# A change to a kernel

A Trainium2 kernel in Tile for eight cores. Each change is traced through the code before it is run; then its result is given, and at the end why.

## The inputs

From the reference program:

~~~python
kernel_name = 'mk_macaron_d1_jaxref_r8_ae5849'
~~~

The reference program's inputs, by name, type and shape, before any split over the cores:

~~~text
L0_attn_x: bfloat16 [1, 2048, 128]
L0_attn_Wqkv: bfloat16 [128, 384]
L0_attn_Wproj: bfloat16 [128, 128]
L0_ffn_Wqkv: bfloat16 [6, 128, 3072]
L0_ffn_q_scale: bfloat16 [6, 64]
L0_ffn_k_scale: bfloat16 [6, 64]
L0_ffn_Wo: bfloat16 [6, 1024, 128]
L0_ffn_ln_g: bfloat16 [6, 128]
L0_ffn_ln_b: bfloat16 [6, 128]
L0_ffn_W1: bfloat16 [6, 128, 682]
L0_ffn_b1: bfloat16 [6, 682]
L0_ffn_W2: bfloat16 [6, 341, 128]
L0_ffn_b2: bfloat16 [6, 128]
~~~

## The kernel

This version passes the check below. Lines that stand in the diff are not repeated here, as marked.

~~~python
import numpy as np
import ml_dtypes
import concourse.bass as bass
import concourse.tile as tile
from concourse import mybir
F32 = mybir.dt.float32
BF = mybir.dt.bfloat16
OP = mybir.AluOpType
AF = mybir.ActivationFunctionType
AX = mybir.AxisListType.X
DEPTH = 6
HALF = 341
NEG = -30000.0
SHARD = ("core_a", "core_b", "hbm")
def input_shard_spec():
    return {
        "L0_attn_x": (None, SHARD, None),
        "L0_ffn_Wo": (None, SHARD, None),
    }
def _constants():
    p = np.arange(128)
    c = {}
    c["ident"] = np.eye(128)
# ... lines 24 to 38 stand in the diff
            w = t + 2 * hf
            lsel[32 * w : 32 * w + 32, t, 64 * hf : 64 * hf + 64] = 1
    c["lsel"] = lsel.reshape(128, -1)
# ... lines 42 to 52 stand in the diff
    ls[64:, 1] = 1
    c["sums"] = ls
    sub = np.zeros((128, 4, 128))
    for j in range(4):
        sub[32 * j, j, :64] = -1
        sub[32 * j + 1, j, 64:] = -1
    c["sub"] = sub.reshape(128, -1)
    offs, cols, n = {}, [], 0
    for key, v in c.items():
        offs[key] = (n, n + v.shape[1])
# ... lines 63 to 69 stand in the diff
    for r in range(8):
        tt = 256 * r + np.arange(256)
        fr = tt[None, :] * inv_freq[:, None]
# ... lines 73 to 85 stand in the diff
    xx = np.arange(3968) - 1920
    caust = np.where(p[:, None] <= xx[None, :], 0.0, NEG)
    return const, offs, percore, caus.astype(ml_dtypes.bfloat16), caust.astype(ml_dtypes.bfloat16)
def kernel(tc, ins, outs):
    nc = tc.nc
    const_np, offs, percore_np, caus_np, caust_np = _constants()
    d_const = nc.inline_tensor(const_np)
    d_core = nc.inline_tensor(percore_np)
    d_caus = nc.inline_tensor(caus_np)
    d_caust = nc.inline_tensor(caust_np)
    pid = nc.partition_id()
    x_in = ins["L0_attn_x"]
    Wqkv, Wo = ins["L0_ffn_Wqkv"], ins["L0_ffn_Wo"]
    out = outs[0]
    import contextlib
    with contextlib.ExitStack() as es:
# ... lines 102 to 112 stand in the diff
        def C(name, n=None):
# ... lines 114 to 124 stand in the diff
        nc.scalar.dma_start(out=qrow[6:12, :], in_=ins["L0_ffn_k_scale"][:, :])
        lnrow = cst.tile([12, 128], BF, name="lnrow")
        nc.scalar.dma_start(out=lnrow[0:6, :], in_=ins["L0_ffn_ln_g"][:, :])
        nc.scalar.dma_start(out=lnrow[6:12, :], in_=ins["L0_ffn_ln_b"][:, :])
        b2row = cst.tile([DEPTH, 128], BF, name="b2row")
        nc.scalar.dma_start(out=b2row[:], in_=ins["L0_ffn_b2"][:, :])
        b1r = cst.tile([DEPTH, 2, 342], BF, name="b1r")
        nc.gpsimd.memset(b1r[:], 0.0)
        nc.scalar.dma_start(out=b1r[:, :, 0:HALF], in_=ins["L0_ffn_b1"].rearrange("l (n h) -> l n h", n=2))
        wvwo = wk.tile([128, 2176], BF, name="wvwo", tag="wqkraw", bufs=2)
        wv = wvwo[:, 0:768].rearrange("p (l d) -> p l d", l=DEPTH)
        wo = wvwo[:, 768:1536].rearrange("p (l d) -> p l d", l=DEPTH)
        nc.gpsimd.dma_start(out=wv, in_=Wqkv[:, :, bass.ds(pid * 128 + 2048, 128)].rearrange("l c d -> c l d"))
        nc.scalar.dma_start(out=wo, in_=Wo.rearrange("l d c -> d l c"))
        wqk, wqkraw, w1p, w2 = [], [], [], []
        for l in range(DEPTH):
            a = wk.tile([128, 2176], BF, name="wqkraw", bufs=2)
            nc.sync.dma_start(out=a[:, 0:2048], in_=Wqkv[l, :, 0:2048])
            wqkraw.append(a)
            wqk.append(cst.tile([128, 2, 4, 2, 4, 32], BF, name=f"wqk{l}"))
            b = cst.tile([128, 2, 342], BF, name=f"w1p{l}")
            nc.vector.memset(b[:, :, HALF:342], 0.0)
            nc.sync.dma_start(out=b[:, :, 0:HALF], in_=ins["L0_ffn_W1"][l, :, :].rearrange("c (n h) -> c n h", n=2))
            w1p.append(b)
            d = cst.tile([114, 3, 128], BF, name=f"w2_{l}")
            nc.sync.dma_start(out=d[:, 0:2, :], in_=ins["L0_ffn_W2"][l, 0:228, :].rearrange("(j p) c -> p j c", p=114))
            nc.sync.dma_start(out=d[0:113, 2, :], in_=ins["L0_ffn_W2"][l, 228:341, :])
            w2.append(d)
        wattn = cst.tile([128, 384], BF, name="wattn")
        nc.sync.dma_start(out=wattn[:], in_=ins["L0_attn_Wqkv"][:, :])
        wproj = cst.tile([128, 128], BF, name="wproj")
# ... lines 156 to 169 stand in the diff
        xgn = cst.tile([128, 8, 2, 128], BF, name="xgn")
        og = cst.tile([128, 8, 2, 128], BF, name="og")
        xs1 = [cst.tile([128, 290], BF, name=f"xs1_{i}") for i in range(2)]
        xs2 = [cst.tile([128, 258], BF, name=f"xs2_{i}") for i in range(2)]
        for i in range(2):
# ... lines 175 to 181 stand in the diff
            sem = next(sem_iter)
            cc.remote_dma_broadcast_einops(dst_ap, src, remote_sem=sem, repeat=pat)
            cc.wait_inc(sem, 16, acquire=[dst_tile[:]])
        for l in range(DEPTH):
            tp = ps.tile([128, 512], BF, name="tp", tag="sm")
            T.transpose(tp[:, 0:128], wv[:, l, :], ident)
            wvt = wk.tile([128, 128], BF, name="wvt")
            V.tensor_copy(wvt[:], tp[:, 0:128])
            mine = wk.tile([128, 2, 128], BF, name="wvo_mine", bufs=3)
            for h in range(2):
                pv = ps.tile([128, 512], F32, name="pv", tag="sm")
                T.matmul(pv[:, 0:128], lhsT=wvt[64 * h : 64 * h + 64, :], rhs=wo[64 * h : 64 * h + 64, l, :], start=True, stop=True)
                V.tensor_copy(mine[:, h, :], pv[:, 0:128])
            bcast(wvo[l][:], wvo[l], mine[:].rearrange("p h c -> p (h c)"))
        tabs = [cst.tile([128, 8, 256], BF, name=f"tab{l}") for l in range(DEPTH)]
        tq = ps.tile([128, 512], BF, name="tq", tag="sm")
        T.transpose(tq[0:64, 0:12], qrow[:], ident[0:12, 0:12])
        T.transpose(tq[:, 16:28], lnrow[:], ident[0:12, 0:12])
        qst = cst.tile([64, 12], BF, name="qst")
# ... lines 201 to 208 stand in the diff
            V.tensor_copy(
                sel4[:, p_, :, :],
                ident[0:64, 32 * p_ : 32 * p_ + 32].unsqueeze(1).broadcast_to([64, 4, 32]),
            )
            T.matmul(qrep[:, 12 * p_ : 12 * p_ + 12], lhsT=sel4[:, p_, :, :].rearrange("k r f -> k (r f)"), rhs=qst[:], start=True, stop=True)
        qsc = cst.tile([128, 2, 12], F32, name="qsc")
        V.tensor_copy(qsc[:].rearrange("p a b -> p (a b)"), qrep[:, 0:24])
        def prep_layer(l):
            e = V if l == 0 else G
            t = tabs[l]
            raw = wqkraw[l][:, 0:2048].rearrange("c (q g r p f) -> c q g r p f", q=2, g=4, r=4, p=2)
# ... lines 220 to 233 stand in the diff
                T.transpose(wt[:, 128 * j : 128 * j + 128], wattn[:, 128 * j : 128 * j + 128], ident)
            wts = cst.tile([128, 384], BF, name="wts")
            V.tensor_copy(wts[:], wt[:, 0:384])
            gp = ps.tile([128, 512], F32, name="gp", tag="sm")
            T.matmul(gp[:, 0:128], lhsT=wts[:, 0:128], rhs=wts[:, 128:256], start=True, stop=True)
            T.matmul(gp[:, 128:256], lhsT=wts[:, 256:384], rhs=wproj[:], start=True, stop=True)
            gq = cst.tile([128, 128], BF, name="gq")
            wvp = cst.tile([128, 128], BF, name="wvp")
            V.tensor_scalar(gq[:], gp[:, 0:128], 128.0**-0.5, None, OP.mult)
            V.tensor_copy(wvp[:], gp[:, 128:256])
            return gq, wvp
        def onehot(l):
            return ident[0:DEPTH, l : l + 1].broadcast_to([DEPTH, 128])
        def layernorm(src_bf, dst, n=128, gain=None):
            xc = ps.tile([128, 512], F32, name="xc", tag="sm")
            T.matmul(xc[:, 0:n], lhsT=C("center"), rhs=src_bf, start=True, stop=True)
            sq = wk.tile([128, 128], BF, name="lnsq")
            S.activation(sq[:, 0:n], xc[:, 0:n], AF.Square)
            T.matmul(xc[:, 256 : 256 + n], lhsT=C("mean"), rhs=sq[:, 0:n], start=True, stop=True)
            lnv = wk.tile([128, 128], F32, name="lnv")
            S.activation(lnv[:, 0:n], xc[:, 256 : 256 + n], AF.Ln, bias=eps[:, 0:1])
            rstd = wk.tile([128, 128], F32, name="rstd")
            S.activation(rstd[:, 0:n], lnv[:, 0:n], AF.Exp, scale=-0.5)
            if gain is None:
                V.tensor_tensor(dst, xc[:, 0:n], rstd[:, 0:n], OP.mult)
            else:
                V.scalar_tensor_tensor(dst, xc[:, 0:n], gain, rstd[:, 0:n], OP.mult, OP.mult)
        def write_shift(dst, x, off, c):
            o = off + 128 * c
            V.tensor_copy(dst[0:64, o : o + 128], x[0:64, :])
            G.tensor_copy(dst[64:128, o + 1 : o + 129], x[64:128, :])
# ... lines 265 to 370 stand in the diff
                                            )
                nm = wk.tile([128, 8], BF, name="nm")
                V.tensor_reduce(nm[:].rearrange("p (b n) -> p b n", b=2), ss[:, :, 0:256].rearrange("p b (n k) -> p b n k", n=4), AX, OP.max, negate=True)
                dm = wk.tile([128, 8, 32], BF, name="dm")
                G.tensor_tensor(dm[:], C("i32").unsqueeze(1).broadcast_to([128, 8, 32]), nm[:].unsqueeze(2).broadcast_to([128, 8, 32]), OP.mult)
                for b in range(2):
                    for t in range(2):
                        o = 256 + 128 * t
                        T.matmul(ss[:, b, o : o + 128], lhsT=C("lsel", 2)[:, t, :], rhs=dm[:, 4 * b : 4 * b + 4, :].rearrange("p n i -> p (n i)"), start=False, stop=False, skip_group_check=True)
                pe = wk.tile([128, 2, 256], BF, name="pe")
                S.activation(pe[:], ss[:, :, 256:512], AF.Exp)
                lp = ps.tile([128, 512], F32, name="lp", tag="sm")
                for j in range(4):
                    b, t = j // 2, j % 2
                    T.matmul(lp[32 * j : 32 * j + 32, 0:128], lhsT=C("sums"), rhs=pe[:, b, 128 * t : 128 * t + 128], start=True, stop=True, tile_position=(0, 32 * j))
                lnl = wk.tile([128, 128], BF, name="lnl")
                S.activation(lnl[:], lp[:, 0:128], AF.Ln)
                for j in range(4):
# ... lines 389 to 437 stand in the diff
            gate, xns = {}, {}
            for c in (1, 0):
                xn = wk.tile([128, 128], BF, name="xn")
                layernorm(xs[:, 128 * c : 128 * c + 128], xn[:], gain=lnc[:, l : l + 1])
                xns[c] = xn
            hps = {}
            for c in (1, 0):
                hp = ps2.tile([128, 2, 512], F32, name="hp", tag="ss")
# ... lines 446 to 452 stand in the diff
                gate[c] = wk.tile([114, 384], BF, name="gl")
            with tc.manual_schedule(engines={mybir.EngineType.Activation}):
                for c in (1, 0):
                    S.activation(gate[c][:], hps[c][0:114, 1, 0:384], AF.Gelu)
                S.preload_act_table_set("natural_log_exp_and_others")
            for c in (1, 0):
                hh = wk.tile([114, 3, 128], BF, name="hh")
                V.tensor_tensor(hh[:].rearrange("p j t -> p (j t)"), hps[c][0:114, 0, 0:384], gate[c][:], OP.mult)
                po = ps.tile([128, 512], F32, name="pf", tag="sm")
                for j in range(3):
                    n = 114 if j < 2 else 113
                    T.matmul(po[:, 0:128], lhsT=w2[l][0:n, j, :], rhs=hh[0:n, j, :], start=(j == 0), stop=False)
                T.matmul(po[:, 0:128], lhsT=b2row[:], rhs=onehot(l), start=False, stop=True)
                V.tensor_tensor(x_stack[c][:], po[:, 0:128], x_stack[c][:], OP.add)
                if not last:
                    write_shift(xs1[(i + 1) % 2], x_stack[c], 32, c)
        def ln_plain(dst, c):
            xb = wk.tile([128, 128], BF, name="xb")
            G.tensor_copy(xb[:], x_res[c][:])
            layernorm(xb[:], dst)
        def stack(s):
            for c in (1, 0):
                ln_plain(x_stack[c][:], c)
                write_shift(xs1[(s * DEPTH) % 2], x_stack[c], 32, c)
            for l in range(DEPTH):
                if s == 0 and l + 1 < DEPTH:
                    prep_layer(l + 1)
                i = s * DEPTH + l
                attention(i, l, xs1[i % 2])
                ffn(i, l, l == DEPTH - 1)
            for c in (1, 0):
                V.scalar_tensor_tensor(x_res[c][:], x_stack[c][:], 0.5, x_res[c][:], OP.mult, OP.add)
        xt0 = ps.tile([128, 512], BF, name="xt0", tag="sm")
        for c in range(2):
            T.transpose(xt0[:, 128 * c : 128 * c + 128], x0n[:, c, :], ident)
# ... lines 488 to 512 stand in the diff
        for t in range(2):
            mx = wk.tile([128, 2], F32, name="mx")
            for j in range(2):
                sp = ps2.tile([128, 2, 512], F32, name="sp", tag="ss")
                for b in range(2):
                    k0 = 512 * (2 * j + b)
                    T.matmul(sp[:, b, :], lhsT=ident, rhs=caus[:, k0 + 128 - 128 * t : k0 + 640 - 128 * t], start=True, stop=False)
                    T.matmul(sp[:, b, :], lhsT=qm[:, 128 * t : 128 * t + 128], rhs=xgf[:, k0 : k0 + 512], start=False, stop=True)
                V.tensor_reduce(mx[:, j : j + 1], sp[:].rearrange("p b k -> p (b k)"), AX, OP.max)
            nmx = wk.tile([128, 1], F32, name="nmx")
            V.tensor_reduce(nmx[:], mx[:], AX, OP.max, negate=True)
            dm = wk.tile([128, 128], BF, name="dmm")
            V.tensor_scalar(dm[:], ident, nmx[:, 0:1], None, OP.mult)
            dms.append(dm)
        acc = ps.tile([128, 512], F32, name="acc", tag="sm")
        lacc = ps.tile([128, 512], F32, name="lacc", tag="sm")
        for kq in range(4):
            st = ps2.tile([128, 2, 512], F32, name="st", tag="ss")
            for j in range(4):
                kt = 4 * kq + j
                dst = st[:, j // 2, 256 * (j % 2) : 256 * (j % 2) + 256]
                o = 1920 - 128 * kt
                T.matmul(dst, lhsT=ident, rhs=caust[:, o : o + 256], start=True, stop=False, skip_group_check=True)
                T.matmul(dst, lhsT=xgf[:, 128 * kt : 128 * kt + 128], rhs=qm[:], start=False, stop=False, skip_group_check=True)
                for t in range(2):
                    T.matmul(dst[:, 128 * t : 128 * t + 128], lhsT=ones_bf, rhs=dms[t][:], start=False, stop=True, skip_group_check=True)
            pm = wk3.tile([128, 4, 256], BF, name="pm", tag="ysb")
            S.activation(pm[:].rearrange("p k q -> p (k q)"), st[:].rearrange("p b q -> p (b q)"), AF.Exp)
            for j in range(4):
# ... lines 542 to 565 stand in the diff
            out=out.rearrange("o (r t p) c -> p (o r t) c", r=8, p=128),
            in_=og[:].rearrange("p r t c -> p (r t) c"),
        )
~~~

## The check

Each version is built for the chip and then run in the instruction-level simulator with its race detector on. The run must end, and the outputs must be finite and agree with the reference within bounds. A version can fail by a data race, a semaphore race, a deadlock, NaN or inf, wrong values, a read of memory that it has not written, or a refusal by the build. The simulator fills memory that was never written with NaN and refuses most reads of bytes that still belong to an earlier tile. Tile gives a tile its slot at its first write; tiles of one tag take their slots in the order in which the code first writes them, while other ready work may be reordered; a deadlock over slots is found when the kernel is built. The race detector takes semaphore waits and drains, with what follows from them, as order. Queue order serves between TensorE's matmuls and transposes, except in the row-tile case below; on another engine it does not order a compute instruction's write after an earlier compute instruction's read, whatever the distance. It also counts as data races, when nothing orders them, two engines on one PSUM bank and 32-partition quadrant, reads included; two matmuls from different row tiles of one tiling mode into one bank and quadrant; and two Pool instructions in which different Q7 cores both read or both write the same 16 partitions, the cores being counted from each operand's start partition. A wait on an engine's compute instruction covers its earlier compute instructions. Most reads of SBUF or PSUM bytes last written under another tensor's name are refused, padding included.

## Change 1, to the kernel above

~~~diff
--- before.py
+++ after.py
@@ -24,15 +24,7 @@
     c["center"] = np.eye(128) - 1.0 / 128
     c["mean"] = np.full((128, 128), 1.0 / 128)
     c["ones"] = np.ones((128, 128))
-    seln = np.zeros((128, 4, 16))
-    selb = np.zeros((128, 4, 128))
-    for qk in range(2):
-        for g in range(2):
-            for r in range(4):
-                seln[32 * r : 32 * r + 32, qk * 2 + g, qk * 8 + g * 4 + r] = 1
-                selb[qk * 8 + g * 4 + r, qk * 2 + g, 32 * r : 32 * r + 32] = 1
-    c["seln"] = seln.reshape(128, -1)
-    c["selb"] = selb.reshape(128, -1)
+    c["headsum"] = (p[:, None] // 32 == p[None, :] // 32).astype(float)
     lsel = np.zeros((128, 2, 128))
     for t in range(2):
         for hf in range(2):
@@ -42,11 +34,12 @@
     c["i32"] = (p[:, None] % 32 == np.arange(32)[None, :]).astype(float)
     t = p % 32
     k = np.arange(64)
-    c["masks"] = np.where((k[None] >= t[:, None]) & (k[None] <= t[:, None] + 32), 0.0, NEG)
+    masks = {}
+    masks["masks"] = np.where((k[None] >= t[:, None]) & (k[None] <= t[:, None] + 32), 0.0, NEG)
     i = np.arange(32)
     kk = p % 64
     mt = np.where((kk[:, None] >= i[None]) & (kk[:, None] <= i[None] + 32), 0.0, NEG)
-    c["maskt"] = np.concatenate([mt, mt], 1)
+    masks["maskt"] = mt
     ls = np.zeros((128, 32))
     ls[:64, :] = 1
     ls[:64, 1] = 0
@@ -63,7 +56,7 @@
         n += v.shape[1]
         cols.append(v)
     const = np.concatenate(cols, 1).astype(ml_dtypes.bfloat16)
-    percore = np.zeros((8, 128, 1024 + 96))
+    percore = np.zeros((8, 128, 1024 + 512))
     half = np.arange(0, 64, 2, dtype=np.float64)
     inv_freq = 1.0 / 10000.0 ** (half / 64)
     base = (half + 0.4 * 64) / (1.4 * 64)
@@ -73,13 +66,21 @@
         z = base[:, None] ** ((tt[None, :] - 1024) / 16.0)
         four = np.stack([np.cos(fr) * z, np.sin(fr) * z, np.cos(fr) / z, np.sin(fr) / z], 1)
         percore[r, :, :1024] = np.tile(four.reshape(32, 1024), (4, 1))
-        ms = c["masks"].copy()
-        m0 = c["maskt"][:, :32].copy()
-        if r == 0:
-            ms[:32, :32] = NEG
-            m0[:32] = NEG
-        percore[r, :, 1024:1088] = ms
-        percore[r, :, 1088:1120] = m0
+        full = np.zeros((128, 512))
+        for g in range(2):
+            for ch in range(2):
+                for_s = masks["masks"].copy()
+                for_t = masks["maskt"].copy()
+                if r == 0 and ch == 0:
+                    for_s[:32, :32] = NEG
+                full[:, (2 * g + ch) * 64 : (2 * g + ch) * 64 + 64] = for_s
+                for t2 in range(2):
+                    m = for_t.copy()
+                    if r == 0 and ch == 0 and t2 == 0:
+                        m[:32] = NEG
+                    o = 256 + 128 * t2 + (2 * g + ch) * 32
+                    full[:, o : o + 32] = m
+        percore[r, :, 1024:1536] = full
     percore = percore.reshape(8 * 128, -1).astype(ml_dtypes.bfloat16)
     y = np.arange(3968) - 1920
     caus = np.where(y[None, :] <= p[:, None], 0.0, NEG)
@@ -102,11 +103,11 @@
         ec = es.enter_context
         cst = ec(tc.sbuf_pool(name="cst", bufs=1))
         wk = ec(tc.sbuf_pool(name="wk", bufs=2))
-        wk3 = ec(tc.sbuf_pool(name="wk3", bufs=3))
+        wk3 = ec(tc.sbuf_pool(name="wk3", bufs=4))
         ps = ec(tc.psum_pool(name="ps", bufs=4))
         ps2 = ec(tc.psum_pool(name="ps2", bufs=2))
         V, S, G, T = nc.vector, nc.scalar, nc.gpsimd, nc.tensor
-        x0n = cst.tile([128, 2, 128], BF, name="x0n")
+        x0n = wk.tile([128, 2, 128], BF, name="x0n", tag="io", bufs=3)
         nc.sync.dma_start(out=x0n[:], in_=x_in.rearrange("o (t p) c -> p (o t) c", p=128))
         const = cst.tile(list(const_np.shape), BF, name="const")
         nc.sync.dma_start(out=const[:], in_=d_const[:, :])
@@ -114,11 +115,10 @@
             a, b = offs[name]
             v = const[:, a:b]
             return v if n is None else v.rearrange("p (n m) -> p n m", n=n)
-        core = cst.tile([128, 1120], BF, name="core")
+        core = cst.tile([128, 1536], BF, name="core")
         nc.sync.dma_start(out=core[:], in_=d_core[bass.ds(pid * 128, 128), :])
         btab = core[:, 0:1024].rearrange("p (n t) -> p n t", n=4)
-        mask_s0 = core[:, 1024:1088]
-        mask_t0 = core[:, 1088:1120]
+        mask = core[:, 1024:1536]
         ident = C("ident")
         qrow = cst.tile([12, 64], BF, name="qrow")
         nc.scalar.dma_start(out=qrow[0:6, :], in_=ins["L0_ffn_q_scale"][:, :])
@@ -156,14 +156,16 @@
         nc.sync.dma_start(out=wproj[:], in_=ins["L0_attn_Wproj"][:, :])
         eps = cst.tile([128, 1], F32, name="eps")
         G.memset(eps[:], 1e-5)
+        tiny = cst.tile([128, 1], F32, name="tiny")
+        G.memset(tiny[:], 1e-30)
         ones_bf = C("ones")
         NL = 2 * DEPTH
         rx = [cst.tile([128, 9, 34], BF, name=f"rx{i}") for i in range(DEPTH)] * 2
-        rk = [cst.tile([128, 9, 256], BF, name=f"rk{i}") for i in range(DEPTH)] * 2
+        rk = [cst.tile([128, 9, 2, 128], BF, name=f"rk{i}") for i in range(DEPTH)] * 2
         rf = [cst.tile([128, 9, 2], BF, name=f"rf{i}") for i in range(DEPTH)] * 2
         for i in range(DEPTH):
             G.memset(rx[i][:, 0, :], 0.0)
-            G.memset(rk[i][:, 0, :], 0.0)
+            G.memset(rk[i][:, 0, :, :], 0.0)
             G.memset(rf[i][:, 0, :], 0.0)
         wvo = [cst.tile([128, 8, 256], BF, name=f"wvo{l}") for l in range(DEPTH)]
         xg = cst.tile([128, 8, 256], BF, name="xg")
@@ -175,7 +177,7 @@
             G.memset(xs1[i][:, 288:290], 0.0)
             G.memset(xs2[i][:, 256:258], 0.0)
         shared = rx[:DEPTH] + rk[:DEPTH] + rf[:DEPTH] + wvo + [xg, xgn, og]
-        nsem = 3 * NL + DEPTH + 3
+        nsem = 4 * NL + DEPTH + 3
         cc = ec(tc.collective(replica_groups=[list(range(8))], shared_outs=[t[:] for t in shared], sems=nsem))
         sem_iter = iter(cc.sems)
         def bcast(dst_ap, dst_tile, src, pat="R p f -> S p R f"):
@@ -201,8 +203,10 @@
         V.tensor_copy(qst[:], tq[0:64, 0:12])
         lnc = cst.tile([128, 12], F32, name="lnc")
         V.tensor_copy(lnc[:], tq[:, 16:28])
-        lnb = cst.tile([128, 6], BF, name="lnb")
-        V.tensor_copy(lnb[:], tq[:, 22:28])
+        lnbm = cst.tile([128, DEPTH, DEPTH], BF, name="lnbm")
+        G.memset(lnbm[:], 0.0)
+        for l in range(DEPTH):
+            V.tensor_copy(lnbm[:, l, l : l + 1], tq[:, 22 + l : 23 + l])
         qrep = ps.tile([128, 512], F32, name="qrep", tag="sm")
         sel4 = cst.tile([64, 2, 4, 32], BF, name="sel4")
         for p_ in range(2):
@@ -220,14 +224,18 @@
             for qk in range(2):
                 for p_ in range(2):
                     e.tensor_copy(wqk[l][:, qk, :, p_, :, :], raw[:, qk, :, :, p_, :])
-            for p_ in range(2):
-                q = qsc[:, p_, l : l + 1]
-                k = qsc[:, p_, 6 + l : 7 + l]
-                sg = 1.0 if p_ == 0 else -1.0
-                e.tensor_scalar(t[:, p_, :], btab[:, 0, :], q, 8.0, OP.mult, OP.mult)
-                e.tensor_scalar(t[:, 2 + 1 - p_, :], btab[:, 1, :], q, 8.0 * sg, OP.mult, OP.mult)
-                e.tensor_scalar(t[:, 4 + p_, :], btab[:, 2, :], k, 1.0, OP.mult, OP.mult)
-                e.tensor_scalar(t[:, 6 + 1 - p_, :], btab[:, 3, :], k, sg, OP.mult, OP.mult)
+            for qk in range(2):
+                for p_ in range(2):
+                    sc = qsc[:, p_, 6 * qk + l : 6 * qk + l + 1]
+                    for j in range(2):
+                        f = (8.0 if qk == 0 else 1.0) * (-1.0 if j == 1 and p_ == 1 else 1.0)
+                        e.tensor_scalar(t[:, 4 * j + 2 * qk + p_, :], btab[:, 2 * qk + j, :], sc, f, OP.mult, OP.mult)
+        def prep_bias():
+            bp = ps2.tile([128, 2, 512], F32, name="bp", tag="ss")
+            for l in range(DEPTH):
+                for n in range(2):
+                    T.matmul(bp[0:DEPTH, n, 0:342], lhsT=lnbm[:, l, :], rhs=w1p[l][:, n, :], start=(l == 0), stop=(l == DEPTH - 1))
+            V.tensor_tensor(b1r[:], bp[0:DEPTH, :, 0:342], b1r[:], OP.add)
         def prep_mid():
             wt = ps.tile([128, 512], BF, name="wt", tag="sm")
             for j in range(3):
@@ -265,106 +273,88 @@
         x_stack = [cst.tile([128, 128], F32, name=f"xst{c}") for c in range(2)]
         x_res = [cst.tile([128, 128], F32, name=f"xrs{c}") for c in range(2)]
         S.preload_act_table_set("natural_log_exp_and_others")
-        def attention(i, l, xs, xsn_ps=None):
-            kk = wk.tile([128, 2, 4, 288], BF, name="kk", bufs=1)
+        def attention(i, l, xs):
             bcast(rx[i][:, 1:9, 0:33], rx[i], xs[:, 256:289])
             tab = tabs[l]
             W = wqk[l]
             xsn = wk.tile([128, 2, 2, 128], BF, name="xsn")
-            qq, ysbs = {}, {}
+            qkt, ysbs = {}, {}
             def prologue(c):
                 if c == 0:
                     V.tensor_copy(xs[:, 0:32], rx[i][:, bass.ds(pid, 1), 0:32].rearrange("p a t -> p (a t)"))
                     V.tensor_copy(xs[64:128, 32:33], rx[i][64:128, bass.ds(pid, 1), 32:33].rearrange("p a t -> p (a t)"))
-                toks = xs[:, 32 + 128 * c : 160 + 128 * c]
                 xt = ps.tile([128, 512], BF, name="xt", tag="sm")
                 for t in range(2):
                     T.transpose(xt[:, 128 * t : 128 * t + 128], xs[:, 128 * c + 32 * t : 128 * c + 32 * t + 128], ident)
                 S.activation(xsn[:, c, :, :].rearrange("p t f -> p (t f)"), xt[:, 0:256], AF.Copy)
-            def phase1(c, u):
-                toks = xs[:, 32 + 128 * c : 160 + 128 * c]
-                qk_sb, sq = [], []
+            def phase1(g):
+                u = g // 2
+                if g % 2 == 0:
+                    qkt[u] = wk.tile([128, 2, 2, 2, 288], BF, name="qkt")
+                sb = wk.tile([128, 2, 2, 256], BF, name="sb")
                 for qk in range(2):
                     pq = ps.tile([128, 512], F32, name="pq", tag="sm")
-                    for p_ in range(2):
-                        for g in range(2):
-                            o = (p_ * 2 + g) * 128
-                            T.matmul(pq[:, o : o + 128], lhsT=W[:, qk, 2 * u + g, p_, :, :].rearrange("c r f -> c (r f)"), rhs=toks, start=True, stop=True)
-                    sb = wk.tile([128, 2, 256], BF, name=f"sb{qk}")
-                    S.activation(sb[:].rearrange("p a b -> p (a b)"), pq[:], AF.Copy)
-                    s_ = wk.tile([128, 2, 256], BF, name=f"sq{qk}", tag=f"t{qk}")
-                    (V if qk == 0 else G).tensor_tensor(s_[:], sb[:], sb[:], OP.mult)
-                    qk_sb.append(sb)
-                    sq.append(s_)
-                n2 = ps.tile([128, 512], F32, name="n2", tag="sm")
-                k_ = 0
-                for qk in range(2):
-                    for p_ in range(2):
-                        for g in range(2):
-                            T.matmul(n2[0:16, 0:128], lhsT=C("seln", 4)[:, qk * 2 + g, :], rhs=sq[qk][:, p_, 128 * g : 128 * g + 128], start=(k_ == 0), stop=(k_ == 7))
-                            k_ += 1
-                n2s = wk.tile([16, 128], F32, name="n2s")
-                V.tensor_scalar(n2s[:], n2[0:16, 0:128], 1e-24, None, OP.max)
-                ln2 = wk.tile([16, 128], F32, name="ln2")
-                S.activation(ln2[:], n2s[:], AF.Ln)
-                rn = wk.tile([16, 128], BF, name="rn")
-                S.activation(rn[:], ln2[:], AF.Exp, scale=-0.5)
-                rb = ps.tile([128, 512], F32, name="rb", tag="sm")
-                for j in range(4):
-                    T.matmul(rb[:, 128 * j : 128 * j + 128], lhsT=C("selb", 4)[0:16, j, :], rhs=rn[:], start=True, stop=True)
+                    for c in (1, 0):
+                        for p_ in range(2):
+                            o = p_ * 256 + 128 * c
+                            T.matmul(
+                                pq[:, o : o + 128], lhsT=W[:, qk, g, p_, :, :].rearrange("c r f -> c (r f)"),
+                                rhs=xs[:, 32 + 128 * c : 160 + 128 * c], start=True, stop=True,
+                            )
+                    S.activation(sb[:, qk, :, :].rearrange("p a t -> p (a t)"), pq[:], AF.Copy)
+                sq = wk.tile([128, 2, 2, 256], BF, name="sq", tag="t", bufs=5)
+                V.tensor_tensor(sq[:], sb[:], sb[:], OP.mult)
+                n2 = ps.tile([128, 2, 256], F32, name="n2", tag="sm")
+                for p_ in range(2):
+                    T.matmul(n2[:], lhsT=C("headsum"), rhs=sq[:, :, p_, :], start=(p_ == 0), stop=(p_ == 1))
+                ln2 = wk.tile([128, 2, 256], F32, name="ln2", bufs=1)
+                S.activation(ln2[:], n2[:], AF.Ln, bias=tiny[:, 0:1])
                 rbs = wk.tile([128, 2, 256], BF, name="rbs")
-                S.activation(rbs[:].rearrange("p a b -> p (a b)"), rb[:], AF.Copy)
-                uu = []
-                for qk in range(2):
-                    qn = wk.tile([128, 2, 2, 128], BF, name=f"qn{qk}", tag=f"t{qk}")
-                    V.tensor_tensor(
-                        qn[:].rearrange("p a g t -> p a (g t)"), qk_sb[qk][:], rbs[:, qk, :].unsqueeze(1).broadcast_to([128, 2, 256]), OP.mult
+                S.activation(rbs[:], ln2[:], AF.Exp, scale=-0.5)
+                V.tensor_scalar(rbs[:], rbs[:], 1e12, None, OP.min)
+                qn = wk.tile([128, 2, 2, 256], BF, name="qn", tag="t", bufs=5)
+                V.tensor_tensor(qn[:], sb[:], rbs[:].unsqueeze(2).broadcast_to([128, 2, 2, 256]), OP.mult)
+                us = []
+                for j in range(2):
+                    u_ = wk.tile([128, 2, 2, 256], BF, name=f"u{j}", tag="t", bufs=5)
+                    V.tensor_tensor(u_[:].rearrange("p q a t -> p (q a t)"), qn[:].rearrange("p q a t -> p (q a t)"), tab[:, 4 * j : 4 * j + 4, :].rearrange("p n t -> p (n t)"), OP.mult)
+                    us.append(u_)
+                V.tensor_tensor(qkt[u][:, g % 2, :, :, 32:288], us[0][:], us[1][:, :, ::-1, :], OP.add)
+                if g % 2 == 1:
+                    ksend = wk.tile([128, 128], BF, name="ksend")
+                    G.tensor_copy(ksend[:].rearrange("p (g a t) -> p g a t", g=2, a=2), qkt[u][:, :, 1, :, 256:288])
+                    bcast(rk[i][:, 1:9, u, :], rk[i], ksend[:])
+            def phase2(u, rr):
+                ysb = wk3.tile([128, 2, 512], BF, name="ysb")
+                ysbs[u, rr] = ysb
+                if rr == 0:
+                    V.tensor_copy(
+                        qkt[u][:, :, 1, :, 0:32],
+                        rk[i][:, bass.ds(pid, 1), u, :].rearrange("p o (g a t) -> p (o g) a t", g=2, a=2),
                     )
-                    u0 = wk.tile([128, 2, 2, 128], BF, name=f"u0{qk}", bufs=4 if qk == 0 else 1)
-                    u1 = wk.tile([128, 2, 2, 128], BF, name=f"u1{qk}", bufs=4 if qk == 0 else 1)
-                    for j, (u_, src) in enumerate(((u0, qn[:]), (u1, qn[:, ::-1, :, :]))):
-                        tb = tab[:, 4 * qk + 2 * j : 4 * qk + 2 * j + 2, 128 * c : 128 * c + 128]
-                        V.tensor_tensor(u_[:], src, tb.unsqueeze(2).broadcast_to([128, 2, 2, 128]), OP.mult)
-                    uu.append((u0, u1))
-                V.tensor_tensor(
-                    kk[:, :, 2 * u : 2 * u + 2, 32 + 128 * c : 160 + 128 * c], uu[1][0][:], uu[1][1][:], OP.add
-                )
-                if c == 1 and u == 1:
-                    ksend = wk.tile([128, 256], BF, name="ksend", bufs=1)
-                    V.tensor_copy(ksend[:].rearrange("p (a g t) -> p a g t", a=2, g=4), kk[:, :, :, 256:288])
-                    bcast(rk[i][:, 1:9, :], rk[i], ksend[:])
-                if c == 0 and u == 0:
-                    V.tensor_copy(kk[:, :, :, 0:32], rk[i][:, bass.ds(pid, 1), :].rearrange("p o (a g t) -> p (o a) g t", a=2, g=4))
-                qq[c, u] = uu[0]
-            def phase2(c, rr):
-                ysb = wk3.tile([128, 2, 2, 256], BF, name="ysb")
-                ysbs[c, rr] = ysb
                 ss = ps2.tile([128, 2, 512], F32, name="ss")
-                ms = mask_s0 if c == 0 else C("masks")
                 for b in range(2):
-                    T.matmul(ss[:, b, 0:256].rearrange("p (n k) -> p n k", n=4), lhsT=ident, rhs=ms.unsqueeze(1).broadcast_to([128, 4, 64]), start=True, stop=False, skip_group_check=True)
-                    for t in range(2):
-                        mt = mask_t0 if (c == 0 and t == 0) else C("maskt")[:, 0:32]
-                        o = 256 + 128 * t
-                        T.matmul(ss[:, b, o : o + 128].rearrange("p (n k) -> p n k", n=4), lhsT=ident, rhs=mt.unsqueeze(1).broadcast_to([128, 4, 32]), start=False, stop=False, skip_group_check=True)
+                    T.matmul(ss[:, b, :], lhsT=ident, rhs=mask, start=True, stop=False, skip_group_check=True)
                 for kind in range(2):
-                    for g in range(4):
-                        for b in range(2):
-                            r = 2 * rr + b
-                            rows = slice(32 * r, 32 * r + 32)
-                            for a in range(2):
-                                for j in range(2):
-                                    for w in range(4):
-                                        q_ = qq[c, g // 2][j][rows, a, g % 2, 32 * w : 32 * w + 32]
-                                        k_ = kk[rows, a, g, 128 * c + 32 * w : 128 * c + 32 * w + 64]
+                    for c in (1, 0):
+                        for w in (3, 2, 1, 0):
+                            for g in range(2):
+                                for a in range(2):
+                                    for b in range(2):
+                                        r = 2 * rr + b
+                                        rows = slice(32 * r, 32 * r + 32)
+                                        t0 = 128 * c + 32 * w
+                                        q_ = qkt[u][rows, g, 0, a, 32 + t0 : 64 + t0]
+                                        k_ = qkt[u][rows, g, 1, a, t0 : t0 + 64]
                                         t, hf = w % 2, w // 2
                                         if kind == 0:
+                                            o = 64 * (2 * g + c)
                                             T.matmul(
-                                                ss[32 * w : 32 * w + 32, b, 64 * g : 64 * g + 64], lhsT=q_, rhs=k_,
+                                                ss[32 * w : 32 * w + 32, b, o : o + 64], lhsT=q_, rhs=k_,
                                                 start=False, stop=False, tile_position=(32 * r, 32 * w), skip_group_check=True,
                                             )
                                         else:
-                                            o = 256 + 128 * t + 32 * g
+                                            o = 256 + 128 * t + 32 * (2 * g + c)
                                             T.matmul(
                                                 ss[64 * hf : 64 * hf + 64, b, o : o + 32], lhsT=k_, rhs=q_,
                                                 start=False, stop=False, tile_position=(32 * r, 64 * hf), skip_group_check=True,
@@ -389,49 +379,54 @@
                     b, t = j // 2, j % 2
                     o = 256 + 128 * t
                     T.matmul(ss[:, b, o : o + 128], lhsT=C("sub", 4)[:, j, :], rhs=lnl[:], start=False, stop=True, skip_group_check=True)
-                pn = wk.tile([128, 2, 2, 128], BF, name="pn")
-                S.activation(pn[:].rearrange("p b t n -> p b (t n)"), ss[:, :, 256:512], AF.Exp)
+                pn = wk.tile([128, 2, 2, 2, 2, 32], BF, name="pn")
+                S.activation(pn[:].rearrange("p b t g c n -> p b (t g c n)"), ss[:, :, 256:512], AF.Exp)
                 for hf in range(2):
                     y = ps.tile([128, 512], F32, name="y", tag="sm")
-                    for t in range(2):
-                        T.matmul(
-                            y[:, 256 * t : 256 * t + 256].rearrange("p (b n) -> p b n", b=2),
-                            lhsT=xsn[64 * hf : 64 * hf + 64, c, t, :],
-                            rhs=pn[64 * hf : 64 * hf + 64, :, t, :],
-                            start=True, stop=True,
-                        )
-                    (S.copy if hf == 0 else V.tensor_copy)(ysb[:, hf, :, :].rearrange("p t n -> p (t n)"), y[:])
-            def finish(c):
+                    for c in range(2):
+                        for t in range(2):
+                            o = (2 * c + t) * 128
+                            T.matmul(
+                                y[:, o : o + 128].rearrange("p (b g n) -> p b g n", b=2, g=2),
+                                lhsT=xsn[64 * hf : 64 * hf + 64, c, t, :],
+                                rhs=pn[64 * hf : 64 * hf + 64, :, t, :, c, :],
+                                start=True, stop=True,
+                            )
+                    (S.copy if hf == 0 else V.tensor_copy)(ysb[:, hf, :], y[:])
+            def finish():
                 po = ps.tile([128, 512], F32, name="po", tag="sm")
                 k_ = 0
-                for rr in range(2):
-                    for b in range(2):
-                        for g in range(4):
-                            h = 4 * g + 2 * rr + b
-                            o = b * 128 + g * 32
-                            T.matmul(
-                                po[:, 0:128].rearrange("p (w i) -> p w i", w=4),
-                                lhsT=wvo[l][:, h // 2, 128 * (h % 2) : 128 * (h % 2) + 128],
-                                rhs=ysbs[c, rr][:, :, :, o : o + 32].rearrange("p f t i -> p (f t) i"),
-                                start=(k_ == 0), stop=(k_ == 15),
-                            )
-                            k_ += 1
-                V.tensor_tensor(x_stack[c][:], po[:, 0:128], x_stack[c][:], OP.add)
-                write_shift(xs2[i % 2], x_stack[c], 0, c)
-                if c == 1:
-                    bcast(rf[i][:, 1:9, 0:1], rf[i], xs2[i % 2][:, 256:257])
+                for u in range(2):
+                    for rr in range(2):
+                        for b in range(2):
+                            for g in range(2):
+                                h = 4 * (2 * u + g) + 2 * rr + b
+                                o = b * 64 + g * 32
+                                T.matmul(
+                                    po[:, 0:256].rearrange("p (w i) -> p w i", w=8),
+                                    lhsT=wvo[l][:, h // 2, 128 * (h % 2) : 128 * (h % 2) + 128],
+                                    rhs=ysbs[u, rr][:].rearrange("p f (ct k i) -> p (f ct) k i", ct=4, k=4)[:, :, 2 * b + g, :],
+                                    start=(k_ == 0), stop=(k_ == 15),
+                                )
+                                k_ += 1
+                pov = po[:, 0:256].rearrange("p (f c n) -> p f c n", f=2, c=2)
+                for c in (1, 0):
+                    xv = x_stack[c][:].rearrange("p (f n) -> p f n", f=2)
+                    V.tensor_tensor(xv, pov[:, :, c, :], xv, OP.add)
+                    write_shift(xs2[i % 2], x_stack[c], 0, c)
+                    if c == 1:
+                        bcast(rf[i][:, 1:9, 0:1], rf[i], xs2[i % 2][:, 256:257])
             prologue(1)
-            phase1(1, 0)
-            phase1(1, 1)
+            phase1(0)
             prologue(0)
-            phase1(0, 0)
-            phase1(0, 1)
+            phase1(1)
+            phase1(2)
+            phase2(0, 0)
+            phase1(3)
+            phase2(0, 1)
             phase2(1, 0)
             phase2(1, 1)
-            finish(1)
-            phase2(0, 0)
-            phase2(0, 1)
-            finish(0)
+            finish()
         def ffn(i, l, last):
             xs = xs2[i % 2]
             V.tensor_copy(xs[64:128, 0:1], rf[i][64:128, bass.ds(pid, 1), 0:1].rearrange("p a t -> p (a t)"))
@@ -446,7 +441,6 @@
                 for n in (1, 0):
                     for j in range(3):
                         T.matmul(hp[0:114, n, 128 * j : 128 * j + 128], lhsT=b1r[:, n, 114 * j : 114 * j + 114], rhs=onehot(l), start=True, stop=False)
-                        T.matmul(hp[0:114, n, 128 * j : 128 * j + 128], lhsT=w1p[l][:, n, 114 * j : 114 * j + 114], rhs=lnb[:, l : l + 1].broadcast_to([128, 128]), start=False, stop=False)
                         T.matmul(hp[0:114, n, 128 * j : 128 * j + 128], lhsT=w1p[l][:, n, 114 * j : 114 * j + 114], rhs=xns[c][:], start=False, stop=True)
                 hps[c] = hp
             for c in (1, 0):
@@ -488,25 +482,26 @@
         for c in (1, 0):
             V.tensor_copy(x_res[c][:], xt0[:, 128 * c : 128 * c + 128])
         prep_layer(0)
+        prep_bias()
         stack(0)
         caus = wk.tile([128, 2176], BF, name="caus", tag="wqkraw", bufs=2)
         caust = wk.tile([128, 2176], BF, name="caust", tag="wqkraw", bufs=2)
         nc.sync.dma_start(out=caus[:], in_=d_caus[:, bass.ds(1792 - pid * 256, 2176)])
         nc.sync.dma_start(out=caust[:], in_=d_caust[:, bass.ds(pid * 256, 2176)])
         gq, wvp = prep_mid()
-        xh = cst.tile([128, 256], BF, name="xh")
+        xh = wk.tile([128, 256], BF, name="xh", tag="io", bufs=3)
         for c in (1, 0):
             ln_plain(xh[:, 128 * c : 128 * c + 128], c)
         bcast(xg[:], xg, xh[:])
         tp = ps.tile([128, 512], BF, name="tpm", tag="sm")
         for c in range(2):
             T.transpose(tp[:, 128 * c : 128 * c + 128], xh[:, 128 * c : 128 * c + 128], ident)
-        xhn = cst.tile([128, 256], BF, name="xhn")
+        xhn = wk.tile([128, 256], BF, name="xhn", tag="io", bufs=3)
         V.tensor_copy(xhn[:], tp[:, 0:256])
         bcast(xgn[:].rearrange("p r a b -> p r (a b)"), xgn, xhn[:])
         qp = ps.tile([128, 512], F32, name="qp", tag="sm")
         T.matmul(qp[:, 0:256], lhsT=gq[:], rhs=xh[:], start=True, stop=True)
-        qm = cst.tile([128, 256], BF, name="qm")
+        qm = wk.tile([128, 256], BF, name="qm", tag="io", bufs=3)
         V.tensor_copy(qm[:], qp[:, 0:256])
         xgf = xg[:].rearrange("p r t -> p (r t)")
         dms = []
@@ -542,24 +537,23 @@
                 kt = 4 * kq + j
                 T.matmul(acc[:, 0:256], lhsT=xgn[:, kt // 2, kt % 2, :], rhs=pm[:, j, :], start=(kt == 0), stop=(kt == 15))
                 T.matmul(lacc[:, 0:256], lhsT=ones_bf, rhs=pm[:, j, :], start=(kt == 0), stop=(kt == 15))
-        lnm = cst.tile([128, 256], F32, name="lnm")
-        S.activation(lnm[:], lacc[:, 0:256], AF.Ln)
-        rlm = cst.tile([128, 256], F32, name="rlm")
-        S.activation(rlm[:], lnm[:], AF.Exp, scale=-1.0)
-        ym = cst.tile([128, 256], BF, name="ym")
-        V.tensor_tensor(ym[:], acc[:, 0:256], rlm[:], OP.mult)
+        lnrl = wk.tile([128, 2, 256], F32, name="lnrl", tag="ln2", bufs=1)
+        S.activation(lnrl[:, 0, :], lacc[:, 0:256], AF.Ln)
+        S.activation(lnrl[:, 1, :], lnrl[:, 0, :], AF.Exp, scale=-1.0)
+        ym = wk.tile([128, 256], BF, name="ym", tag="io", bufs=3)
+        V.tensor_tensor(ym[:], acc[:, 0:256], lnrl[:, 1, :], OP.mult)
         om = ps.tile([128, 512], F32, name="om", tag="sm")
         T.matmul(om[:, 0:256], lhsT=wvp[:], rhs=ym[:], start=True, stop=True)
         for c in (1, 0):
             V.tensor_tensor(x_res[c][:], om[:, 128 * c : 128 * c + 128], x_res[c][:], OP.add)
         stack(1)
-        xo = cst.tile([128, 256], BF, name="xo")
+        xo = wk.tile([128, 256], BF, name="xo", tag="io", bufs=3)
         for c in (1, 0):
             V.tensor_copy(xo[:, 128 * c : 128 * c + 128], x_res[c][:])
         to = ps.tile([128, 512], BF, name="to", tag="sm")
         for c in range(2):
             T.transpose(to[:, 128 * c : 128 * c + 128], xo[:, 128 * c : 128 * c + 128], ident)
-        xon = cst.tile([128, 256], BF, name="xon")
+        xon = wk.tile([128, 256], BF, name="xon", tag="io", bufs=3)
         V.tensor_copy(xon[:], to[:, 0:256])
         bcast(og[:].rearrange("p r a b -> p r (a b)"), og, xon[:])
         nc.sync.dma_start(
~~~

### Trace

1. Hunks in order.
 - `seln`/`selb` become `headsum`; masks leave `const` and form a 512-column block in `percore`; `core` grows from 1120 to 1536 columns.
 - `wk3` goes to 4 bufs; `x0n`, `xh`, `xhn`, `qm`, `ym`, `xo`, `xon` share tag `io` (3 bufs); `lnm`/`rlm` become `lnrl` in tag `ln2`.
 - `tiny` is new; `rk` is split by `u`; `nsem` becomes `4 * NL + DEPTH + 3`.
 - `lnb` becomes `lnbm` with `prep_bias`; table order changes in `prep_layer`.
 - `attention` is regrouped: `phase1(g)` handles both chunks, `phase2(u, rr)` both chunks, there is one `finish()`, and the call order is new.

2. Masks. Scores for (g,c) go to `o = 64 * (2 * g + c)` and `256 + 128 * t + 32 * (2 * g + c)`; `full` uses the same offsets. Core 0 masks the halo only for ch 0, with t2 0 in the transposed part. `rhs=mask` is N=512, one bank of `ss`, with `start=True` first in that bank. The layouts agree.

3. Row tiles in `phase2`. Of the score matmuls, bank b receives only r = 2*rr+b: for rr=0, bank 0 gets rows 0-31 and bank 1 rows 32-63. Different row tiles of one tiling mode never share a bank within one `ss`. No conflict arises here.

4. Rotation. `us[0] + us[1][:, :, ::-1, :]` for a=0 gives x0·cos·s0 + x1·(−sin)·s1, because `f` is negative at j=1, p_=1. For a=1 it gives x1·cos·s1 + x0·sin·s0. The old expression had the same terms, and adding the q halves before the dot product is linear. APs have three free dims, as did the old broadcast form.

5. Norms. `headsum` sums within 32-row heads, p_ accumulates over two matmuls in one bank (2×256 fp32), and `tiny` keeps Ln finite. Clamping by 1e12 is harmless for ordinary inputs.

6. `prep_bias`. `lnbm[:, l, :]` is zero except column l, so row l of `bp` receives W1ᵀ·lnb for layer l. The two n values sit in different banks, with start at l=0 and stop at l=5. Column 341 of `w1p` is zeroed. `b1r` is loaded before. This matches the removed per-layer matmul.

7. Semaphores. Per layer: rx 1, rk 2, rf 1, so 4·12 = 48; plus 6 for `wvo` and 3 for xg, xgn, og gives 57 = `nsem`.

8. SBUF bytes per partition, padded to 32.
 - cst: const 2944, core 3072, small rows 2016, wqk 24576, w1p 8256, w2 4608, wattn/wproj/eps/tiny 1088, rx 3840, rk 27648, rf 384, wvo 24576, three gathers 12288, xs 2304, tabs 24576, small q/ln tiles 800, mid weights 1280, residuals 2048. Sum 146304.
 - wk: io 1536, wqkraw 8704, wvt and mine 2048, layernorm 2560, xsn 2048, qkt 9216, sb 4096, t 10240, ln2 2048, rbs 2048, ksend 512, nm/dm 1088, pe 2048, lnl 512, pn 2048, ffn and rest 4736. Sum 55488.
 - wk3: 8192.
 - Total 209984, under about 208 KiB. PSUM is 4 + 2·2 = 8 banks. It fits.

9. Slots. `t` takes sq, qn, u0, u1 per group from five slots, each released by its group. Four `ysb` live until `finish` in four slots, and `pm` comes after they are free. `io`: x0n, xh, xhn fill three; qm then takes x0n's, long consumed. No cycle shows.

10. `finish`. `ysb` column is (2c+t)·128 + b·64 + g·32; the view `(ct k i)` with k=2b+g picks it. Output w = hf·4+2c+t, and `pov` splits f, c, n=(t,i), which is token 64hf+32t+i. Correct.

11. `qkt` columns. q reads from 32 upward, written by the `OP.add` line into 32:288. k reads t0:t0+64; columns 0:32 come from `rk[i]` at `rr == 0`, before the matmuls. `ksend` takes 256:288 after both g are done. Closed.

12. The new call order is `prologue(1)`, `phase1(0)`, `prologue(0)`. Question: does `phase1(0)` need anything `prologue(0)` writes? `prologue(0)` performs `V.tensor_copy(xs[64:128, 32:33], rx[i][64:128, bass.ds(pid, 1), 32:33]...)`. `phase1(0)` loops `for c in (1, 0)` and at c=0 reads `rhs=xs[:, 32 + 128 * c : 160 + 128 * c]`, that is xs[0:128, 32:160]. Column 32 on partitions 64-127 is inside that read.

13. Who else writes xs1[0][64:128, 32]? `write_shift` at off 32, c=0: o=32, rows 0-63 columns 32:160, rows 64-127 columns 33:161. At c=1: rows 64-127 columns 161:289. The setup loop's `G.memset(xs1[i][:, 288:290], 0.0)` covers columns 288-289; the loop body consists of it and the xs2 memset. So column 32 of the upper half has only one writer, in `prologue(0)`. In the old order both prologues preceded `phase1(0, 0)`, the first c=0 projection.

14. Could scheduling rescue it? Tile derives dependencies from traced order: a read traced before the write is a write-after-read, so the copy must follow the matmul. At i=0, g=0, c=0 the matmuls read 64 elements of xs1[0] that nothing has written. At i=1 the same holds for xs1[1]; from i=2 the column holds layer i−2's halo. The later groups g=1..3 come after `prologue(0)` and read a valid column.

15. Consequence. The unwritten bytes are NaN in the simulator. The originating fault is the read of never-written SBUF by the first projection of layer 0, certain on every schedule and core.

16. Weighing: the build's space, semaphores and slots close, bank tiling closes, and the arithmetic elsewhere matches. The first fault met is the read in step 12; stale halo values in later layers come after. The forecast is a read of unwritten memory, with NaN as the nearest alternative name.

Verdict before the run: it reads memory that it has not written, or goes out of bounds (chance of passing: 4 in 100).

### Result

The version read memory that it had not written, or went out of bounds.

~~~text
concourse.bass_interp.WorkerFailure: Worker process crashed during simulation: 1 (exit code 1), 2 (exit code 1), 3 (exit code 1), 4 (exit code 1), 5 (exit code 1), 6 (exit code 1), 7 (exit code 1), 8 (exit code 1)
Worker 1 raised RuntimeError: Attempt to read data for sbuf tensor xs1_0_247 (id: 69) accessed memory that's partially uninitialized
(The other workers' errors are in this exception's `raised`, and on stderr.)
~~~

## Trying a fix

Steps 12 to 15 found this fault. The message's `xs1_0_247` is `xs1[0]`, whose column 32 on partitions 64-127 is unwritten when `phase1(0)` projects chunk 0. The repair puts `prologue(0)`, its only writer, before `phase1(0)`; an initial memset would leave stale halos in later layers.

~~~diff
--- before.py
+++ after.py
@@ -418,6 +418,6 @@
                         bcast(rf[i][:, 1:9, 0:1], rf[i], xs2[i % 2][:, 256:257])
             prologue(1)
+            prologue(0)
             phase1(0)
-            prologue(0)
             phase1(1)
             phase1(2)
~~~

With the copy from `rx[i]` traced before every chunk 0 projection, each matmul waits for the halo, in layer 0 and in all later ones. Both prologues use the same tiles as before, so semaphore count and SBUF space stay. The slot order of `xt` against `pq` changes, without a cycle. What remains is the untested part behind the first read: the split `rk` broadcasts, the Pool copy into `ksend`, and the rounding of the summed q. The recounted indices agree. Chance of passing: 82 in 100.

The patched version passed the check.

The run confirms the repair in the simulator; the patched version was not run on a chip. The patch cures the fault: group 0's chunk 0 projections now read the halo of their own layer. It gives up one overlap: the chunk 1 projections of group 0 read nothing that `prologue(0)` writes, yet now stand behind its transposes, which do need the halo, in the code's TensorE order. Every other part of change 1 stays.

## Why change 1 failed

Tile takes dependencies from traced order, so a read traced before a write gets no data from it. Change 1 makes each `phase1(g)` project both chunks, so even the first call needs the halo column. The passing kernel was protected because its earliest projection of chunk 0 was in `phase1(0, 0)`, after `prologue(0)`.

A chip would be harmed too: by the code, group 0's token 0 is projected from whatever the upper half of that column holds: unwritten bytes in the first two layers, as each uses its own `xs1` tile, and from the third layer on the halo of two layers before (not run).

The trace in hindsight. Steps 12 to 14 decided it and hold. The message names no instruction, but by the code only group 0's c=0 projections read that column before `prologue(0)` writes it.

Step 8's items for `cst` add to 146304 and those for `wk` to 55488, as it says. Its verdict that space suffices is borne out, as the patched version built.

The doubts on space, bank tiling, slots, semaphore count and index layout are settled by the patched version's pass, for the simulator only.

Step 13's account of the setup loop is right: the whole loop body stands in the diff.

To carry over. When calls are regrouped or reordered, list the bytes each call reads, by partition and column, and check that the write meant to supply each of them still comes earlier in the code. Here that write was the copy of the halo column.
